# A change to a kernel

A Trainium2 kernel in raw Bass. Each change is traced through the code before it is run; then its result is given, and at the end why.

## The inputs

From the reference program:

~~~python
kernel_name = 'mk_adaln_attn_ffn_d1_seqx_r8_65ba74'
~~~

The reference program's inputs, by name, type and shape:

~~~text
x: float32 [4, 256, 256]
fside_BxSxS_0: float32 [4, 256, 256]
cond_512: float32 [4, 64]
L0_cond_w: float32 [256]
L0_cond_u: float32 [256]
L0_attn_Wq: float32 [256, 2048]
L0_attn_Wk: float32 [256, 512]
L0_attn_Wv: float32 [256, 512]
L0_attn_Wg: float32 [2048, 4]
L0_attn_Wd: float32 [512, 4]
L0_attn_Wo: float32 [2048, 256]
L0_cond2_w: float32 [256]
L0_cond2_u: float32 [256]
L0_ffn_gate_weight: float32 [64, 256]
L0_ffn_gate_up_weights: float32 [64, 256, 192]
L0_ffn_down_weights: float32 [64, 96, 256]
~~~

## The kernel

This version passes the check below. Parts that the changes do not touch are left out, as marked.

~~~python
from contextlib import ExitStack
import numpy as np
import concourse.bass as bass
from concourse import mybir
ALU = mybir.AluOpType
ACT = mybir.ActivationFunctionType
AX = mybir.AxisListType
F32 = mybir.dt.float32
F32R = mybir.dt.float32r
U32 = mybir.dt.uint32
I32 = mybir.dt.int32
SP_ENGINE = mybir.EngineType.SP
# ... lines 13 to 15 left out
P = 128
KIB = 1024
# ... lines 18 to 24 left out
def adaln_attn_ffn(nc, x_t, side_t, cond, wu_t, wq_l, wk_l, wv_l, wq_t, wv_t, wgd_l, wo_l, gw_t, experts, out):
    _, NB, CC, T = side_t.shape
    C = CC * P
    NT = NB * T
    NTB = NT // P
    TB = T // P
    HD = P
    H = wq_l.shape[2] // HD
    KV = wk_l.shape[2] // HD
    G = H // KV
    NE = gw_t.shape[2]
    EW = experts.shape[2]
    I2 = (EW - C) // CC
    I = I2 // 2
    TD = cond.shape[1]
    TOPK = 8
    SCALE = float(HD) ** -0.5
    NU = NB * KV
    RW = C + 4
    CAP = NT
    HALF = NT // 2
    R = P // 2
    MORE = P
    NMORE = CAP // R - 1
    NROW = 10
# ... lines 50 to 56 stand in the diff
    bias_d = nc.dram_tensor("bias_rows", [NB, KV, T], F32, kind="Internal").ap()
    empty_d = nc.dram_tensor("empty_rows", [NB, KV, T], F32, kind="Internal").ap()
    slot_d = nc.dram_tensor("slot_rows", [NE * CAP, RW], F32, kind="Internal").ap()
    pair_d = nc.dram_tensor("pair_rows", [NPAIR, C], F32, kind="Internal").ap()
    with ExitStack() as ctx:
        slab_base = [0]
        slab = ctx.enter_context(nc.sbuf_tensor("slab", [P, SLAB // 4], F32))
        base = nc.sbuf_base - SLAB
        def at(name, shape, off, dt=F32):
            return nc.alloc_sbuf_tensor_at(name, shape, dt, offset=base + off)
        def sem(name):
            return ctx.enter_context(nc.semaphore(name))
        ps = ctx.enter_context(nc.psum_tensor("ps", [P, 8, BANK], F32))
        o = 0
        def take(n):
            nonlocal o
            r = o
            o += n
            return r
# ... lines 76 to 101 left out
        gs = tiny("gs", [P, TB, KV])
# ... lines 103 to 136 left out
        wo_sb = at("wo_sb", [P, H, C], take(16 * KIB))
# ... lines 138 to 143 left out
        r3 = take(16 * KIB)
        row_off = take(3 * KIB)
        rows_off = [take(TOPK * RW * 4), r2 + 12 * KIB]
        spare = take(5 * KIB)
        assert o <= SLAB, o / KIB
        wT = at("wT", [P, H, C], r2)
        wvT = at("wvT", [P, KV, C], r2 + 16 * KIB)
# ... lines 151 to 164 left out
        lg0 = [at(f"lg0_{i}", [P, G, P], r3 + 6 * KIB * i) for i in range(2)]
        lg1 = [at(f"lg1_{i}", [P, G, T], r3 + 6 * KIB * i + 2 * KIB) for i in range(2)]
        oT = at("oT", [P, G, T], r3 + 12 * KIB)
        gmix = at("gmix", [KV, 2, C], row_off)
        brow = at("brow", [8, P], row_off + KIB + 512)
        bscan = at("bscan", [8, P], row_off + 2 * KIB)
        erow = at("erow", [8, P], row_off + 2 * KIB + 512)
        zero = at("zero", [P, RW], rows_off[0])
        rows = [at(f"rows{i}", [P, TOPK, RW], off) for i, off in enumerate(rows_off + [r3])]
# ... lines 174 to 176 left out
        rl, rrep, picked, rcomb, key = (at(n, [P, TB, NE], h0 + 2 * KIB + 512 * i)
                                        for i, n in enumerate(("rl", "rrep", "picked", "rcomb", "key")))
# ... lines 179 to 181 left out
        before = at("before", [P, 3, NE], row_off)
        e_base = at("e_base", [P, NE], row_off + 768)
        pair_slot = at("pair_slot", [P, NTB, TOPK], row_off + 1024, U32)
        rtop = at("rtop", [P, TB, TOPK], row_off + 1280)
        rmx = at("rmx", [P, TB], row_off + 1344)
        rs8 = at("rs8", [P, TB], row_off + 1376)
        ri8 = at("ri8", [P, TB], row_off + 1408)
        cond_b = at("cond_b", [P, NB * TD], k0)
        t_left, t_num, t_has = (at(n, [P, NE, NMORE], off) for n, off in (
            ("t_left", r1 + 12 * KIB), ("t_num", r1), ("t_has", h0)))
# ... lines 192 to 200 stand in the diff
        to_dump = at("to_dump", [P, (NE + MORE) // 2], take(384))
        dest = at("dest", [P, (NE + MORE) // 2], take(384), U32)
        assert o <= 24 * KIB
        o = spare
        t_off = at("t_off", [P, 2, MORE // 2], take(512), I32)
        t_rows = at("t_rows", [P, MORE], take(512), I32)
        aact = [at(f"aact{i}", [P, 2, I], off) for i, off in enumerate((aact0, take(2 * I * 4)))]
        row_size = (RW * 4 + 31) // 32 * 32
        xrow = [at(f"xrow{i}", [P, RW], take(row_size) if i < 3 else (i - 3) * row_size) for i in range(NROW)]
        assert (NROW - 3) * row_size <= 8 * KIB
# ... lines 211 to 217 stand in the diff
        ld_wgd, ld_wvt, ld_wtq = sem("ld_wgd"), sem("ld_wvt"), [sem(f"ld_wtq{i}") for i in range(4)]
        ld_cond, ld_wu, ld_gw, ld_wk, ld_wv, ld_wq, ld_wo = (
            sem(n) for n in ("ld_cond", "ld_wu", "ld_gw", "ld_wk", "ld_wv", "ld_wq", "ld_wo"))
        ident_ready = sem("ident_ready")
        gate_mix = sem("gate_mix")
        gmix_out, gmix_turned = sem("gmix_out"), sem("gmix_turned")
        gate_mix_out = sem("gate_mix_out")
        sig_ready = sem("sig_ready")
# ... lines 226 to 259 left out
        cols_read = sem("cols_read")
# ... lines 261 to 264 left out
        xt_done, xt_copied, gu_done, silu_done, act_ready, at_done, at_copied, dn_done, out_copied, dest_ready = (
            sem(n) for n in ("xt_done", "xt_copied", "gu_done", "silu_done", "act_ready", "at_done", "at_copied", "dn_done",
                             "out_copied", "dest_ready"))
        scattered = [sem(f"scattered{i}") for i in range(NOUT)]
# ... lines 269 to 282 left out
        job_no = {j: i for i, j in enumerate(jobs)}
# ... lines 284 to 289 left out
        def routed(u, step):
            return [b for b, r in enumerate(routed_from) if r + step == u]
# ... lines 292 to 297 left out
        def sent_in(u):
            return [t for t, r in enumerate(block_round) if r == u]
# ... lines 300 to 308 left out
        NDBL = len(SEQ)
        pair_ld = [[wts_ld[2 * r + h] for h in range(2)] for r in range(TOPK)]
        wts_landing = 16 * (PER // 2)
        pair_landing = wts_landing + 16
        GROUPS = [[d] for d in range(TOPK // 2)] + [[d, d + 1] for d in range(TOPK // 2, NDBL, 2)]
        NG = len(GROUPS)
        group_of = {d: g for g, ds in enumerate(GROUPS) for d in ds}
        FIRST_EXTRA = SEQ.index(FIXED)
# ... lines 317 to 322 stand in the diff
        late_two = free_scored + 7
        def two_kept(i):
            return wts[:, 2 * i * EW:2 * (i + 1) * EW].rearrange("p (e n) -> p e n", e=2)
# ... lines 326 to 332 stand in the diff
        def _(sp):
            by_batch = lambda a, b: a[:, :, b * T:(b + 1) * T]
            sp.dma_start(by_batch(vT, 0), side_t[:, 0]).then_inc(ld_side[0], 16)
            sp.dma_start(wu[:], wu_t).then_inc(ld_wu, 16)
            sp.dma_start(cond_b[:], cond.rearrange("(o b) d -> o (b d)", o=1).to_broadcast([P, NB * TD])).then_inc(ld_cond, 16)
            sp.dma_start(wgd_sb[:], wgd_l).then_inc(ld_wgd, 16)
            for i in range(KV):
                sp.dma_start(wT[:, i * G:(i + 1) * G], wq_t[:, i * G:(i + 1) * G]).then_inc(ld_wtq[i], 16)
# ... lines 341 to 350 left out
            for b in range(NB):
# ... lines 352 to 367 left out
                if b == 0:
                    sp.wait_ge(zeroed, 1)
                    first_rows = slot_d.rearrange("(e r) c -> r e c", e=NE)[0:R]
                    sp.dma_start(first_rows, zero[0:R].unsqueeze(1).to_broadcast([R, NE, RW])).then_inc(zeroed, 16)
            def load_two(i):
                sp.dma_start(two_kept(i), two_experts(i)).then_inc(wts_ld[2 * i // PER], 16)
            def load_rows(d, first):
                if d >= NROW:
                    sp.wait_ge(dest_ready, group_of[d - NROW] + 1)
                for h in range(2):
                    sp.dma_start(xrow[d % NROW][h * R:(h + 1) * R], slot_d[first[h], :]).then_inc(rows_ld[d % NROW], 16)
# ... lines 379 to 391 left out
            for d in range(NDBL):
# ... lines 393 to 398 left out
                if j < FIXED:
                    load_rows(d, [slice((2 * j + h) * CAP, (2 * j + h) * CAP + R) for h in range(2)])
                else:
# ... lines 402 to 404 left out
                    if m % AHEAD == 0:
                        _, r16 = nc.values_load_multi_w_load_instructions(
                            t_rows[0:1, 2 * m:2 * (m + AHEAD)], engines=[SP_ENGINE], min_val=0, max_val=NE * CAP - R,
# ... lines 408 to 410 left out
                    load_rows(d, [bass.ds(r, R) for r in base_of[m]])
            sp.wait_ge(dn_done, group_of[LAST_EXTRA] + 1)
            for r in range(TOPK):
                last = NDBL - TOPK // 2 + r // 2
                if r % 2 == 0:
                    for i in range(NOUT) if r == 0 else [last % NOUT]:
                        sp.wait_ge(scattered[i], 16 * len(range(i, last + 1, NOUT)))
# ... lines 418 to 430 left out
        def _(pool):
# ... lines 432 to 439 left out
            def cond_products(job):
# ... lines 441 to 443 left out
                nc.gpsimd.tensor_tensor(eukv[:], euk[:], vT[:, :, b * T:(b + 1) * T], ALU.mult).then_inc(cond_uv, 1)
# ... lines 445 to 455 left out
            def number_rows(t):
# ... lines 457 to 459 left out
                nc.gpsimd.iota(r[:, :, C + 1], pattern=[[NT, TOPK]], base=t, channel_multiplier=NTB,
# ... lines 461 to 463 left out
            def number_last_rows(t):
                r = rows[row_buf(t)]
                if t == LAST[1]:
                    pool.wait_ge(pt_done, 3 * NU)
                    nc.gpsimd.memset(r[:, :, C:RW], 0.0).then_inc(pad_set, 1)
# ... lines 469 to 471 left out
                nc.gpsimd.iota(r[:, :, C + 1], pattern=[[NT, TOPK]], base=t, channel_multiplier=NTB,
# ... lines 473 to 497 left out
            for u in range(NU):
# ... lines 499 to 511 left out
                if u == KV:
# ... lines 513 to 519 left out
                    nc.gpsimd.iota(i_off[:], pattern=[[R, NMORE]], base=R, channel_multiplier=0, allow_small_or_imprecise_dtypes=True)
                    nc.gpsimd.iota(ei_row[:], pattern=[[CAP, NE], [R, NMORE]], base=0, channel_multiplier=0,
# ... lines 522 to 527 left out
                    for r in rows[:2]:
                        nc.gpsimd.memset(r[:, :, C:RW], 0.0).then_inc(pad_set, 1)
# ... lines 530 to 538 left out
            number_last_rows(LAST[0])
            pool.wait_ge(ids_set, NTB)
            for j in range(TOPK):
                k = TOPK - 1 - j
                for i, t in enumerate(LAST):
                    pool.wait_ge(rows_x, t + 1)
                    pool.wait_ge(rows_w, TOPK * LAST[0] + 2 * j + i + 1)
                    nc.gpsimd.indirect_dma_start(
# ... lines 547 to 552 stand in the diff
                nc.gpsimd.indirect_dma_start(
                    out=pair_d, out_offset=bass.IndirectOffsetOnAxis(ap=dest[:, d:d + 1], axis=0),
                    in_=out_rows(d), in_offset=None, bounds_check=NPAIR - 1, oob_is_err=False).then_inc(scattered[d % NOUT], 16)
        @block.scalar
        def _(act):
            seq = [0]
            def link(ins):
                seq[0] += 1
                ins.then_inc(act_seq, 1)
                act.wait_ge(act_seq, seq[0])
            copy = lambda o_, i_, s=1.0: nc.scalar.activation(o_, i_, ACT.Copy, scale=s)
            def proj_hi_part(j):
# ... lines 565 to 568 left out
                if kind == "Q":
                    p3 = p.rearrange("p (m t) -> p m t", m=2)
                    copy(qh[:, 2 * h:2 * h + 2, :], p3[:, :, P:T], -SCALE)
                    copy(qf[:, 2 * h:2 * h + 2, :], p3[:, :, 0:P], -SCALE).then_inc(proj_hi, 1)
                elif kind == "K":
# ... lines 574 to 576 left out
                    copy(kf[:, 2 * h:2 * h + 2, :], p3[:, :, 0:P])
                    copy(kh[:, 2 * h:2 * h + 2, :], p3).then_inc(proj_hi, 1)
                elif kind == "V":
                    if h == 0:
                        copy(vf[i % 2][:, h, 0:BANK // 2], p[:, 0:BANK // 2]).then_inc(proj_hi, 1)
                    else:
                        copy(vf[i % 2][:, h, :], p)
                        copy(vh1[i % 2][:], p).then_inc(proj_hi, 1)
                elif kind == "G":
                    copy(gd[:], p[:, 0:TB * 2 * KV].rearrange("p (t e) -> p t e", t=TB)).then_inc(proj_hi, 1)
                    act.wait_ge(proj_lo, k + 1)
                    nc.scalar.activation(gs[:], ge[:], ACT.Exp).then_inc(gate_exp, 1)
                else:
                    if i > 0:
                        act.wait_ge(rows_stored, 32 * i)
                    copy(brow[:], p[0:8, 0:P]).then_inc(proj_hi, 1)
# ... lines 593 to 596 left out
            def h_hi_part(b):
                act.wait_ge(h_full, b + 1)
                copy(hh[:, b % 2], hf[:, b % 2]).then_inc(h_hi, 1)
            def normalise(u):
                act.wait_ge(recips, u + 1)
                for lg, c in ((lg0, 0), (lg1, G)):
                    for h in range(G):
                        t = lg[u % 2][:, h, :]
                        ins = copy(t, t, rinv[:, u % 2, c + h:c + h + 1])
# ... lines 606 to 633 left out
            def fill_rows(t):
# ... lines 635 to 640 left out
                copy(rows[row_buf(t)][:, :, 0:C], ps[:, turn_bank(t), 0:C].unsqueeze(1).to_broadcast([P, TOPK, C])).then_inc(rows_x, 1)
# ... lines 642 to 652 left out
            def wq_high(n):
                act.wait_ge(ld_wq, 16)
                w = slice(n * G * HD, (n + 1) * G * HD)
                copy(wqh[:, :, w], wq_raw[:, :, w]).then_inc(wq_hi, 1)
            act.wait_ge(gate_mix, 1)
            copy(gmix[:], ps[0:KV, 7, :].rearrange("p (s c) -> p s c", s=2)).then_inc(gmix_out, 1)
            act.wait_ge(gmix_turned, 1)
            copy(wgd[:].rearrange("p c (s n) -> p s c n", s=2),
# ... lines 661 to 663 left out
            for i, j in enumerate(first_projs[:4]):
# ... lines 665 to 676 left out
            for u in range(NU):
                n = u % KV
                early, late = round_parts(u)
                for i in range(3):
                    act.wait_ge(pt_done, 3 * u + i + 1)
                    copy(pt[i][:], ps[:, turned_bank[i], :]).then_inc(pt_copied, 1)
# ... lines 683 to 702 left out
                for i in range(2):
                    act.wait_ge(ot_done, 2 * u + i + 1)
                    copy(oT[:, :, i * P:(i + 1) * P], ps[:, 5 + i, :].rearrange("p (g q) -> p g q", g=G)).then_inc(ot_copied, 1)
# ... lines 706 to 724 left out
                        h_hi_part(jb)
            load_table(ACT.Sigmoid, 0)
            for i in range(TB):
                sig_block(i)
            load_table(ACT.Exp, 1)
            route_exp(NB - 1)
            for t in LAST:
                fill_rows(t)
# ... lines 733 to 748 stand in the diff
                act.wait_ge(dn_done, a + 1)
                act.wait_ge(dest_ready, a + 1)
                for x in GROUPS[a]:
                    if x >= NOUT:
                        act.wait_ge(scattered[x % NOUT], 16 * (x // NOUT))
# ... lines 754 to 760 stand in the diff
                    act.wait_ge(rows_ready, 1)
                nc.scalar.dma_start(two_kept(i), two_experts(i)).then_inc(wts_ld[2 * i // PER], 16)
            dn_off = {}
            def copy_down(g):
                for d in GROUPS[g]:
                    m = SEQ[d] - FIXED
                    if m < 0:
                        continue
                    if m == 0:
                        act.wait_ge(rows_ready, 1)
                        for i in range(LOADS):
                            act.wait_ge(wts_ld[i], wts_landing)
                        for i in range(3):
                            act.wait_ge(scattered[i], 16)
                    if m % AHEAD == 0:
                        _, o8 = nc.values_load_multi_w_load_instructions(
                            t_off[0:1, 1, m:m + AHEAD], engines=[ACT_ENGINE], min_val=0, max_val=(NE - 1) * EW,
                            skip_runtime_bounds_check_because="each is 0 or an expert's number times the width of its weights")
                        for k in range(AHEAD):
                            dn_off[m + k] = o8[k]
                    if m >= NCOPY:
                        act.wait_ge(dn_done, group_of[FIRST_EXTRA + m - NCOPY] + 1)
                    copy(copy_dn[m % NCOPY][0:I], wts[0:I, bass.ds(dn_off[m] + CC * I2, C)]).then_inc(dn_copied, 1)
            for k in range(NTB // 2):
# ... lines 785 to 801 stand in the diff
                        load_two(i)
                    next_two += 3
                elif g > 2:
                    for i in range(next_two, min(next_two + len(outs), FIXED)):
                        load_two(i)
                        next_two += 1
            for i in range(2):
                act.wait_ge(pe_folded, i + 1)
                copy(pairs[0][:, HB + 2 * i:HB + 2 * i + 2], ps[:, i, :].rearrange("p (b c) -> p b c", b=2)).then_inc(y_copied, 1)
        @block.vector
        def _(dve):
# ... lines 813 to 819 left out
            def cond_part(c, b, part):
# ... lines 821 to 830 left out
                elif part == 1:
                    dve.wait_ge(cond_exp, n + 1)
                    link(V.tensor_tensor(ekv[:], ek[:], v, ALU.mult))
                    for cc in range(CC):
                        dd = d(cc).to_broadcast([P, T])
                        V.tensor_tensor_scan(out=nf[:, cc, :], data0=dd, data1=ekv[:, cc, :], initial=0.0, op0=ALU.mult, op1=ALU.add)
                        ins = V.tensor_tensor_scan(out=df[:, cc, :], data0=dd, data1=ek[:, cc, :], initial=0.0, op0=ALU.mult, op1=ALU.add)
# ... lines 838 to 846 left out
                else:
                    dve.wait_ge(cond_sum, 2 * (n + 1))
                    if c == 0:
                        link(V.scalar_tensor_tensor(out=nf[:], in0=nf[:], scalar=ofac[:, b:b + 1], in1=df[:], op0=ALU.mult, op1=ALU.mult))
                        dve.wait_ge(sig_ready, b + 1)
                        V.tensor_tensor(hf[:, b % 2], nf[:], sig[:, :, b * T:(b + 1) * T], ALU.mult).then_inc(h_full, 1)
                    else:
                        link(V.scalar_tensor_tensor(out=sig[:, :, b * T:(b + 1) * T], in0=nf[:], scalar=ofac[:, b:b + 1], in1=df[:], op0=ALU.mult, op1=ALU.mult))
            def rev(a):
                return a[:, ::-1]
            def scan_back(c, b, cc):
                dd = decay[:, c, cc, b:b + 1].to_broadcast([P, T])
                V.tensor_tensor_scan(out=rev(nb_[:, cc, 0:T]), data0=dd, data1=rev(ekv[:, cc, :]), initial=0.0, op0=ALU.mult, op1=ALU.add)
                return V.tensor_tensor_scan(out=rev(db_[:, cc, 0:T]), data0=dd, data1=rev(ek[:, cc, :]), initial=0.0, op0=ALU.mult, op1=ALU.add)
            def join_scans(c, b, scanned):
                link(scanned)
                for cc in range(CC):
                    dd = decay[:, c, cc, b:b + 1]
                    V.scalar_tensor_tensor(out=nf[:, cc, :], in0=nb_[:, cc, 1:T + 1], scalar=dd, in1=nf[:, cc, :], op0=ALU.mult, op1=ALU.add)
                    ins = V.scalar_tensor_tensor(out=df[:, cc, :], in0=db_[:, cc, 1:T + 1], scalar=dd, in1=df[:, cc, :], op0=ALU.mult, op1=ALU.add)
# ... lines 867 to 870 left out
            def proj_lo_part(j):
# ... lines 872 to 875 left out
                if kind == "Q":
                    s_ = slice(2 * h, 2 * h + 2)
                    V.scalar_tensor_tensor(out=ql[:, s_, :], in0=p.rearrange("p (m t) -> p m t", m=2)[:, :, P:T], scalar=-SCALE,
                                           in1=f32(qh[:, s_, :]), op0=ALU.mult, op1=ALU.subtract).then_inc(proj_lo, 1)
# ... lines 880 to 888 left out
                elif kind == "G":
                    V.tensor_scalar(ge[:], gd[:, :, 0:KV], -1.0, SIG_CAP, ALU.mult, ALU.min).then_inc(proj_lo, 1)
                    dve.wait_ge(gate_exp, i + 1)
                    link(V.tensor_scalar(gs[:], gs[:], 1.0, None, ALU.add))
                    link(V.reciprocal(gs[:], gs[:]))
                    link(V.scalar_tensor_tensor(out=gs[:], in0=gs[:], scalar=FLT_MIN, in1=gs[:], op0=ALU.is_ge, op1=ALU.mult))
                    link(V.tensor_tensor(gb[:], gs[:], gd[:, :, KV:2 * KV], ALU.mult))
                    link(V.scalar_tensor_tensor(out=gs[:], in0=gb[:], scalar=FLT_MIN, in1=gb[:], op0=ALU.is_ge, op1=ALU.mult))
                    link(V.tensor_scalar(gb[:], gs[:], FLT_MIN, -BIG, ALU.is_ge, ALU.mult))
                    V.scalar_tensor_tensor(out=bneg[:].rearrange("p n t -> p t n"), in0=gb[:], scalar=BIG, in1=gs[:],
                                           op0=ALU.add, op1=ALU.subtract).then_inc(bias_ready, 1)
                else:
# ... lines 901 to 905 left out
                    V.tensor_scalar(erow[:], bscan[:], BIG / 2, 1.0 / T, ALU.is_ge, ALU.mult).then_inc(empty_ready, 1)
# ... lines 907 to 919 left out
            def row_sums(u):
                dve.wait_ge(exps, 3 * u + 3)
                link(V.scalar_tensor_tensor(out=rsum[:, u % 2, 0:G], in0=mneg[:, u % 2, 0:G], scalar=float(T - P) / BIG,
                                            in1=rsum[:, u % 2, 0:G], op0=ALU.mult, op1=ALU.add))
# ... lines 924 to 926 left out
            def route_h(b):
                dve.wait_ge(sig2_ready, b + 1)
                s_ = slice(b * T, (b + 1) * T)
                V.tensor_tensor(vT[:, :, s_], vT[:, :, s_], sig[:, :, s_], ALU.mult).then_inc(h2_full, 1)
# ... lines 931 to 934 left out
            def route_pick(b):
# ... lines 936 to 948 left out
                link(V.tensor_tensor(rrep[:], rl[:], picked[:], ALU.mult))
                link(V.tensor_reduce(rs8[:], rrep[:], AX.X, ALU.add))
                link(V.reciprocal(ri8[:], rs8[:]))
                link(V.tensor_tensor(rcomb[:], rrep[:], wide(ri8[:]), ALU.mult))
            def route_key(b):
# ... lines 954 to 957 left out
                link(V.tensor_tensor(key[:], key[:], picked[:], ALU.mult))
# ... lines 959 to 964 left out
            def route_rows(n):
# ... lines 966 to 971 left out
                for k in range(TOPK):
                    V.scalar_tensor_tensor(out=hit[:, k, :], in0=key[:, t, :], scalar=ktop[:, n, k:k + 1], in1=rcomb[:, t, :],
                                           op0=ALU.is_equal, op1=ALU.mult, accum_out=rows[n % 2][:, k, C:C + 1]).then_inc(rows_w, 1)
# ... lines 975 to 982 left out
            link(V.tensor_scalar(dfac[:], tf[:], 0.5, 0.5, ALU.mult, ALU.add))
            V.tensor_scalar(ofac[:], tf[:], 0.2, 0.8, ALU.mult, ALU.add)
            for c in range(2):
                for cc in range(CC):
                    ins = V.tensor_scalar(decay[:, c, cc, :], dfac[:], edec[:, c, cc:cc + 1], None, ALU.mult)
# ... lines 988 to 991 left out
            for acc, scanned in ((df, db_), (nf, nb_)):
                for cc in range(CC):
                    ins = V.scalar_tensor_tensor(out=acc[:, cc, :], in0=scanned[:, cc, 1:T + 1], scalar=decay[:, 0, cc, 0:1],
                                                 in1=acc[:, cc, :], op0=ALU.mult, op1=ALU.add)
# ... lines 996 to 1019 left out
            for u in range(NU):
# ... lines 1021 to 1060 left out
                if u == NU - 1:
                    dve.wait_ge(out_done, NB)
                    xs = xT[:, :, b * T:(b + 1) * T]
                    link(V.tensor_tensor(xs, ps[:, 7, :].rearrange("p (m t) -> p m t", m=CC), xs, ALU.add))
                elif n == KV - 1:
                    dve.wait_ge(out_done, b + 1)
                    xs = xT[:, :, b * T:(b + 1) * T]
                    V.tensor_tensor(xs, ps[:, 7, :].rearrange("p (m t) -> p m t", m=CC), xs, ALU.add).then_inc(x_added, 1)
# ... lines 1069 to 1085 left out
            def add_block(i):
                dve.wait_ge(out_done, NB + i + 1)
                xs = xT[:, :, last_cols(i)]
                V.tensor_tensor(xs, ps[:, i, 0:CC * P].rearrange("p (m t) -> p m t", m=CC), xs, ALU.add).then_inc(x_added, 1)
            def h2_block(i):
                dve.wait_ge(sig2_ready, NB + i)
                s_ = last_cols(i)
                V.tensor_tensor(vT[:, :, s_], vT[:, :, s_], sig[:, :, s_], ALU.mult).then_inc(h2_full, 1)
# ... lines 1094 to 1097 left out
            def slots_block(i):
# ... lines 1099 to 1102 left out
                link(V.tensor_tensor(key[:, i, :], key[:, i, :], picked[:, i, :], ALU.mult))
                link(V.max(ktop[:, LAST[i], :], key[:, i, :]))
                link(V.tensor_scalar(pair_slot[:, LAST[i], :], ktop[:, LAST[i], :], -1.0, None, ALU.add))
            def last_hit(m):
# ... lines 1107 to 1110 left out
                V.scalar_tensor_tensor(out=hit[:, m % TOPK, :], in0=key[:, i, :], scalar=ktop[:, n, k:k + 1], in1=rcomb[:, i, :],
                                       op0=ALU.is_equal, op1=ALU.mult, accum_out=rows[row_buf(n)][:, k, C:C + 1]).then_inc(rows_w, 1)
# ... lines 1113 to 1128 left out
            link(V.tensor_scalar(upper[:], iota_p[:], float(R), float(R), ALU.is_ge, ALU.mult))
            link(V.tensor_tensor(row_in[:], iota_p[:], upper[:], ALU.subtract))
            link(V.tensor_scalar(row_back[:], row_in[:], -1.0, float(R - 1), ALU.mult, ALU.add))
# ... lines 1132 to 1134 left out
            part = lambda h: slice(h * R, (h + 1) * R)
# ... lines 1136 to 1138 left out
            link(V.tensor_scalar(to_dump[:, 0:FIXED], valid[:, 0:FIXED], 1.0, dump_p[:, 0:1], ALU.is_lt, ALU.mult))
            V.tensor_tensor(t_left[:], cnt.unsqueeze(2).to_broadcast([P, NE, NMORE]),
                            i_off[:].unsqueeze(1).to_broadcast([P, NE, NMORE]), ALU.subtract).then_inc(cols_read, 1)
            dve.wait_ge(cols_read, 1)
            def tile_table(step):
                if step == 0:
                    V.tensor_scalar(t_num[:], t_left[:], float(R), None, ALU.min)
                    link(V.tensor_scalar(t_has[:], t_left[:], 0.0, None, ALU.is_gt))
                elif step == 1:
                    V.tensor_tensor_scan(out=flat(t_left[:]), data0=ones[:, 0:1].to_broadcast([P, NE * NMORE]), data1=flat(t_has[:]),
                                         initial=0.0, op0=ALU.mult, op1=ALU.add)
                    link(V.tensor_tensor(ei_row[:], t_num[:], ei_row[:], ALU.add))
                    link(V.tensor_tensor(t_left[:], t_left[:], t_has[:], ALU.mult))
                elif step < 5:
                    of = (ei_row, t_num, ei_off)[step - 2]
                    link(V.scalar_tensor_tensor(out=flat(t_has[:]), in0=flat(t_left[:]), scalar=tile_no[:, 0:1], in1=flat(of[:]),
                                                op0=ALU.is_equal, op1=ALU.mult, accum_out=t_cols[:, step - 2:step - 1]))
                    if step == 4:
                        V.tensor_copy(t_has[:, 0, 0:1], t_cols[:, 0:1]).then_inc(cols_ready, 1)
                else:
# ... lines 1159 to 1165 left out
                    V.tensor_scalar(to_dump[:, FIXED:FIXED + EXTRA], valid[:, FIXED:FIXED + EXTRA], 1.0, dump_p[:, 0:1], ALU.is_lt,
                                    ALU.mult).then_inc(cols_read, 1)
            def copy_turned_rows(g):
                n = len(GROUPS[g])
                dve.wait_ge(xt_done, g + 1)
                if g >= len(xg):
                    dve.wait_ge(gu_done, g - len(xg) + 1)
                V.tensor_copy(xg[g % len(xg)][:, 0:n].rearrange("p k a t -> p (k a t)"), ps[:, g % 2, 0:n * C]).then_inc(xt_copied, 1)
            def find_rows(g):
                if GROUPS[g][0] == FIRST_EXTRA:
                    dve.wait_ge(cols_read, 2)
                for d in GROUPS[g]:
                    j = SEQ[d]
                    V.tensor_copy(wcol[:, d:d + 1], xrow[d % NROW][:, C:C + 1])
                    ins = V.scalar_tensor_tensor(out=dest[:, d:d + 1], in0=xrow[d % NROW][:, C + 1:C + 2], scalar=valid[:, j:j + 1],
                                                 in1=to_dump[:, j:j + 1], op0=ALU.mult, op1=ALU.add)
                ins.then_inc(dest_ready, 1)
            def weigh(u):
                dve.wait_ge(silu_done, u + 1)
# ... lines 1185 to 1192 stand in the diff
                for d in GROUPS[g]:
                    m = SEQ[d] - FIXED
                    if m < 0:
                        continue
                    if m == 0:
                        dve.wait_ge(rows_ready, 1)
                        for i in range(LOADS):
                            dve.wait_ge(wts_ld[i], wts_landing)
                    if m % AHEAD == 0:
                        _, o8 = nc.values_load_multi_w_load_instructions(
                            t_off[0:1, 1, m:m + AHEAD], engines=[DVE_ENGINE], min_val=0, max_val=(NE - 1) * EW,
                            skip_runtime_bounds_check_because="each is 0 or an expert's number times the width of its weights")
                        for k in range(AHEAD):
                            gu_off[m + k] = o8[k]
                    if m >= NCOPY:
                        dve.wait_ge(gu_done, group_of[FIRST_EXTRA + m - NCOPY] + 1)
# ... lines 1209 to 1224 stand in the diff
                    tile_table(0)
                    tile_table(1)
                elif g == 1:
                    tile_table(2)
                    tile_table(3)
                elif g == 2:
                    tile_table(4)
            for r in range(TOPK):
# ... lines 1233 to 1238 left out
        def _(pe):
# ... lines 1240 to 1243 left out
            T_ = lambda o_, i_, n=P: nc.tensor.transpose(o_, i_, ident[0:n, 0:n])
            pe.wait_ge(ld_wgd, 16)
            for m in range(H):
                if m % G == 0:
                    pe.wait_ge(ld_wtq[m // G], 16)
                nc.tensor.matmul(ps[0:KV, 7, 0:C], wgd_sb[:, m, :], wT[:, m, :], start=(m == 0), stop=(m == H - 1))
            pe.wait_ge(ld_wvt, 16)
            for m in range(KV):
                ins = nc.tensor.matmul(ps[0:KV, 7, C:2 * C], wgd_sb[:, H + m, :], wvT[:, m, :], start=(m == 0), stop=(m == KV - 1))
# ... lines 1253 to 1255 left out
            for j in range(2 * CC):
                ins = T_(ps[:, 6, j * KV:(j + 1) * KV], gmix[:, j // CC, j % CC * P:(j % CC + 1) * P], KV)
            ins.then_inc(gmix_turned, 1)
            def proj(j):
# ... lines 1260 to 1273 left out
                elif kind == "B":
                    pe.wait_ge(bias_ready, b + 1)
                    ins = T_(p[0:8, 0:P], bneg[:].rearrange("p n t -> p (n t)"))
# ... lines 1277 to 1325 left out
            def turn_probs(u):
                for i in range(3):
# ... lines 1328 to 1332 left out
                    for h in range(G):
                        src = lg0[u % 2][:, h, :] if i == 0 else lg1[u % 2][:, h, (i - 1) * P:i * P]
                        ins = T_(ps[:, turned_bank[i], h * P:(h + 1) * P], src)
# ... lines 1336 to 1408 left out
            def turn_block(t, u):
# ... lines 1410 to 1412 left out
                for cc in range(CC):
                    ins = T_(ps[:, turn_bank(t), cc * P:(cc + 1) * P], vT[:, cc, t * P:(t + 1) * P])
# ... lines 1415 to 1449 left out
            def turn_tokens(src, k, done):
                for t in range(2):
                    for cc in range(CC):
                        ins = T_(ps[:, 6 + k % 2, (t * CC + cc) * P:(t * CC + cc + 1) * P],
# ... lines 1454 to 1457 left out
            for i, t in enumerate(LAST):
# ... lines 1459 to 1467 left out
            pe.wait_ge(cols_read, 1)
            pe.wait_ge(x2_copied, NTB // 2)
            off_of = {}
            def turn_rows(g):
                if g >= 2:
                    pe.wait_ge(xt_copied, g - 1)
                for k, d in enumerate(GROUPS[g]):
                    pe.wait_ge(rows_ld[d % NROW], 32 * (d // NROW + 1))
                    for cc in range(CC):
                        ins = T_(ps[:, g % 2, (k * CC + cc) * P:(k * CC + cc + 1) * P], xrow[d % NROW][:, cc * P:(cc + 1) * P])
# ... lines 1478 to 1489 stand in the diff
                    m = SEQ[d] - FIXED
                    if m == 0:
                        pe.wait_ge(rows_ready, 1)
                        for i in range(LOADS):
                            pe.wait_ge(wts_ld[i], wts_landing)
                    if 0 <= m and m % AHEAD == 0:
                        _, o8 = nc.values_load_multi_w_load_instructions(
                            t_off[0:1, 0, m:m + AHEAD], engines=[PE_ENGINE], min_val=0, max_val=(NE - 1) * EW,
                            skip_runtime_bounds_check_because="each is 0 or an expert's number times the width of its weights")
# ... lines 1499 to 1506 stand in the diff
                        pe.wait_ge(wts_ld[2 * j // PER], wts_landing)
                    else:
                        m = j - FIXED
                        pe.wait_ge(gu_copied, m + 1)
                    for cc in range(CC):
                        for h in range(2):
                            if j < FIXED:
                                w = (2 * j + h) * EW + cc * I2
                                moving = wts[:, w:w + I2]
                            elif h == 0:
# ... lines 1517 to 1523 stand in the diff
                pe.wait_ge(at_copied, a + 1)
                if a >= 2:
                    pe.wait_ge(out_copied, a - 1)
                for k, d in enumerate(GROUPS[a]):
                    j = SEQ[d]
                    if j >= FIXED:
                        m = j - FIXED
                        pe.wait_ge(dn_copied, m + 1)
                    for h in range(2):
                        if j < FIXED:
                            w = (2 * j + h) * EW + CC * I2
                            moving = wts[0:I, w:w + C]
                        elif h == 0:
                            moving = wts[0:I, bass.ds(off_of[m] + CC * I2, C)]
                        else:
                            moving = copy_dn[m % NCOPY][0:I, :]
                        ins = nc.tensor.matmul(ps[h * R:(h + 1) * R, 6 + a % 2, k * C:(k + 1) * C], aT[a % 2][0:I, k, h * R:(h + 1) * R], moving,
                                               start=True, stop=True)
                ins.then_inc(dn_done, 1)
# ... lines 1543 to 1563 stand in the diff
            for r in range(-1, TOPK):
                if r >= 0:
                    pe.wait_ge(pair_ld[r][1], pair_landing)
                for i in range(2):
                    terms = x2tm if r < 0 else pairs[r]
                    ins = nc.tensor.matmul(ps[:, i, :], ident[:], terms[:, HB + 2 * i:HB + 2 * i + 2].rearrange("p b c -> p (b c)"),
                                           start=(r < 0), stop=(r == TOPK - 1))
                    if r == TOPK - 1:
# ... lines 1572 to 1591 left out
def kernel(**inputs):
# ... lines 1593 to 1609 left out
    for i, (shape, dtype) in enumerate(_OUTS):
# ... lines 1611 to 1615 left out
~~~

## The check

Each version is built for the chip and then run in the instruction-level simulator with its race detector on. The run must end, and the outputs must be finite and agree with the reference within bounds. A version can fail by a data race, a semaphore race, a deadlock, NaN or inf, wrong values, a read of memory that it has not written, or a refusal by the build. The simulator fills memory that was never written with NaN and refuses most reads of bytes that still belong to an earlier tile. The race detector takes semaphore waits and drains, with what follows from them, as order. Queue order serves between TensorE's matmuls and transposes, except in the row-tile case below; on another engine it does not order a compute instruction's write after an earlier compute instruction's read, whatever the distance. It also counts as data races, when nothing orders them, two engines on one PSUM bank and 32-partition quadrant, reads included; two matmuls from different row tiles of one tiling mode into one bank and quadrant; and two Pool instructions in which different Q7 cores both read or both write the same 16 partitions, the cores being counted from each operand's start partition. A wait on an engine's compute instruction covers its earlier compute instructions. Most reads of SBUF or PSUM bytes last written under another tensor's name are refused, padding included.

## Change 1, to the kernel above

~~~diff
--- before.py
+++ after.py
@@ -50,7 +50,7 @@
     NCOPY = 4
     LOADS = 16
     PER = NE // LOADS
-    NOUT = 6
+    NOUT = 8
     NPAIR = NT * TOPK
     assert C == 256 and T == 256 and G == 4 and NTB == 8 and TOPK == 8
     assert NE + (NT * TOPK - NE) // R <= NE + MORE and NE % (2 * LOADS) == 0
@@ -192,9 +192,9 @@
         wts = at("wts", [P, NE * EW], w_off)
         x2tm = at("x2tm", [P, NTB, C], 8 * KIB)
         o = 16 * KIB
-        xg = [at(f"xg{i}", [P, 2, CC, P], off) for i, off in enumerate((take(2 * KIB), take(2 * KIB), r3 + 10 * KIB, rows_off[0] + NOUT * KIB))]
+        xg = [at(f"xg{i}", [P, 2, CC, P], off) for i, off in enumerate((take(2 * KIB), take(2 * KIB), r3 + 10 * KIB, rows_off[0] + (NOUT - 2) * KIB))]
         wcol = at("wcol", [P, (NE + MORE) // 2], take(384))
-        sact = at("sact", [P, 2, I], take(2 * I * 4))
+        sact = [at(f"sact{i}", [P, 2, I], off) for i, off in enumerate((take(2 * I * 4), row_off + 2 * KIB))]
         aact0 = take(2 * I * 4)
         aT = [at(f"aT{i}", [P, 2, P], off) for i, off in enumerate((take(KIB), r3 + 15 * KIB))]
         valid = at("valid", [P, (NE + MORE) // 2], take(384))
@@ -211,7 +211,7 @@
         copy_gu = [at(f"copy_gu{i}", [P, CC * I2], r3 + i * CC * I2 * 4) for i in range(NCOPY)]
         copy_dn = [at(f"copy_dn{i}", [P, C], r3 + NCOPY * CC * I2 * 4 + i * KIB) for i in range(NCOPY)]
         assert o <= spare + 5 * KIB
-        eout = at("eout", [P, NOUT, C], rows_off[0])
+        eout_pair = [at(f"eout{i}", [P, 2, C], off) for i, off in enumerate([rows_off[0] + 2 * i * KIB for i in range(NOUT // 2 - 1)] + [row_off])]
         eout_first = at("eout_first", [P, 3, C], r3 + 12 * KIB)
         pairs = [at(f"pairs{r}", [P, NTB, C], w_off + 8 * KIB * r) for r in range(TOPK)]
         ld_side, ld_x = [sem(f"ld_side{b}") for b in range(NB)], sem("ld_x")
@@ -317,6 +317,7 @@
         LAST_EXTRA = FIRST_EXTRA + EXTRA - 1
         ROUNDS = [[g] for g in range(TOPK // 2)] + [[g, g + 1] for g in range(TOPK // 2, NG, 2)]
         NR = len(ROUNDS)
+        round_of = {g: r for r, gs in enumerate(ROUNDS) for g in gs}
         TABLE_AT = 5
         IDLE = (5, 2, 3, 2)
         AHEAD = 8
@@ -326,7 +327,13 @@
         def two_experts(i):
             return experts[2 * i:2 * i + 2].rearrange("e p n -> p e n")
         def out_rows(d):
-            return eout_first[:, d] if d < 3 else eout[:, d % NOUT]
+            return eout_first[:, d] if d < 3 else eout_pair[d % NOUT // 2][:, d % 2]
+        PLAIN = 8
+        def gu_bank(u):
+            return 2 + u % 2 if u < PLAIN else (5, 2, 3)[(u - PLAIN) % 3]
+        def gu_before(u):
+            return u - 2 if u < PLAIN else u - 3
+        PACED = range(TOPK // 2, NR - 3)
         block = ctx.enter_context(nc.Block())
         HB = NTB // 2
         @block.sync
@@ -547,6 +554,9 @@
                         out=slot_d, out_offset=bass.IndirectOffsetOnAxis(ap=pair_slot[:, t, k:k + 1], axis=0),
                         in_=rows[row_buf(t)][:, k, :], in_offset=None).then_inc(last_sent[j], 16)
             for d in range(NDBL):
+                r = round_of[group_of[d]]
+                if r in PACED and group_of[d] == ROUNDS[r][0]:
+                    pool.wait_ge(dn_done, ROUNDS[r + 1][-1] + 1)
                 pool.wait_ge(out_copied, group_of[d] + 1)
                 if d >= NOUT:
                     pool.wait_ge(scattered[d % NOUT], 16 * (d // NOUT))
@@ -733,16 +743,16 @@
             load_table(ACT.Silu, 2)
             def copy_turned(a):
                 n = len(GROUPS[a])
-                act.wait_ge(at_done, a + 1)
+                act.wait_ge(at_done, ROUNDS[round_of[a]][-1] + 1)
                 if a >= 2:
                     act.wait_ge(dn_done, a - 1)
-                copy(aT[a % 2][0:I, 0:n, :], ps[0:I, 4 + a % 2, 0:n * P].rearrange("p (k t) -> p k t", k=n)).then_inc(at_copied, 1)
+                copy(aT[a % 2][0:I, 0:n, :], ps[0:I, 4, a % 2 * 2 * P:(a % 2 * 2 + n) * P].rearrange("p (k t) -> p k t", k=n)).then_inc(at_copied, 1)
             def silu(u):
                 n = len(GROUPS[u])
                 act.wait_ge(gu_done, u + 1)
-                if u >= 1:
-                    act.wait_ge(act_ready, u)
-                nc.scalar.activation(sact[:, 0:n, :], ps[:, 2 + u % 2, 0:n * I2].rearrange("p (k i) -> p k i", k=n)[:, :, 0:I],
+                if u >= 2:
+                    act.wait_ge(act_ready, u - 1)
+                nc.scalar.activation(sact[u % 2][:, 0:n, :], ps[:, gu_bank(u), 0:n * I2].rearrange("p (k i) -> p k i", k=n)[:, :, 0:I],
                                      ACT.Silu).then_inc(silu_done, 1)
             def copy_out(a):
                 d, n = GROUPS[a][0], len(GROUPS[a])
@@ -754,7 +764,7 @@
                 if n == 1:
                     copy(out_rows(d), ps[:, 6 + a % 2, 0:C]).then_inc(out_copied, 1)
                 else:
-                    copy(eout[:, d % NOUT:d % NOUT + n, :], ps[:, 6 + a % 2, 0:n * C].rearrange("p (k c) -> p k c", k=n)
+                    copy(eout_pair[d % NOUT // 2][:], ps[:, 6 + a % 2, 0:n * C].rearrange("p (k c) -> p k c", k=n)
                          ).then_inc(out_copied, 1)
             def load_two(i):
                 if i == free_kept:
@@ -785,17 +795,17 @@
                 act.wait_ge(x2_turned, k + 1)
                 copy(x2tm[:, 2 * k:2 * k + 2, :], ps[:, 6 + k % 2, :].rearrange("p (t c) -> p t c", t=2)).then_inc(x2_copied, 1)
             next_two = late_two
-            for g in range(NR + 2):
+            for g in range(NR + 3):
                 us = ROUNDS[g - 1] if 1 <= g <= NR else []
-                outs = ROUNDS[g - 2] if g >= 2 else []
-                for a in outs:
-                    copy_turned(a)
+                outs = ROUNDS[g - 2] if 2 <= g < NR + 2 else []
                 for u in us:
                     silu(u)
                 for a in outs:
+                    copy_turned(a)
+                for a in outs:
+                    copy_down(a)
+                for a in ROUNDS[g - 3] if g >= 3 else []:
                     copy_out(a)
-                for u in us:
-                    copy_down(u)
                 if g == 2:
                     act.wait_ge(last_sent[TOPK - 1], 16 * len(LAST))
                     for i in range(next_two, next_two + 3):
@@ -1185,8 +1195,8 @@
                 if u >= 2:
                     dve.wait_ge(at_done, u - 1)
                 for k, d in enumerate(GROUPS[u]):
-                    ins = V.scalar_tensor_tensor(out=aact[u % 2][:, k, :], in0=sact[:, k, :], scalar=wcol[:, d:d + 1],
-                                                 in1=ps[:, 2 + u % 2, k * I2 + I:(k + 1) * I2], op0=ALU.mult, op1=ALU.mult)
+                    ins = V.scalar_tensor_tensor(out=aact[u % 2][:, k, :], in0=sact[u % 2][:, k, :], scalar=wcol[:, d:d + 1],
+                                                 in1=ps[:, gu_bank(u), k * I2 + I:(k + 1) * I2], op0=ALU.mult, op1=ALU.mult)
                 ins.then_inc(act_ready, 1)
             gu_off = {}
             def copy_gate_up(g):
@@ -1209,16 +1219,16 @@
                     V.tensor_copy(copy_gu[m % NCOPY][:], wts[:, bass.ds(gu_off[m], CC * I2)]).then_inc(gu_copied, 1)
             for g in range(NR + 1):
                 ins_ = ROUNDS[g] if g < NR else []
-                for x in ins_:
-                    copy_turned_rows(x)
-                    find_rows(x)
                 us = ROUNDS[g - 1] if g else []
                 for k in range(max(len(us), len(ins_))):
+                    if k < len(ins_):
+                        copy_turned_rows(ins_[k])
+                        copy_gate_up(ins_[k])
                     if k < len(us):
                         dve.wait_ge(dest_ready, us[k] + 1)
                         weigh(us[k])
-                    if k < len(ins_):
-                        copy_gate_up(ins_[k])
+                for x in ins_:
+                    find_rows(x)
                 if g == TABLE_AT:
                     tile_table(5)
                 if g == 0:
@@ -1478,12 +1488,10 @@
                 ins.then_inc(xt_done, 1)
             def turn_act(a):
                 pe.wait_ge(act_ready, a + 1)
-                if a >= 2:
-                    pe.wait_ge(at_copied, a - 1)
-                if a == TABLE_AT:
-                    pe.wait_ge(cols_read, 2)
+                if a == ROUNDS[round_of[a]][0] and a:
+                    pe.wait_ge(at_copied, a)
                 for k in range(len(GROUPS[a])):
-                    ins = T_(ps[0:I, 4 + a % 2, k * P:(k + 1) * P], aact[a % 2][:, k, :])
+                    ins = T_(ps[0:I, 4, (a % 2 * 2 + k) * P:(a % 2 * 2 + k + 1) * P], aact[a % 2][:, k, :])
                 ins.then_inc(at_done, 1)
             def gate_up(u):
                 for d in GROUPS[u]:
@@ -1499,8 +1507,10 @@
                         for k in range(AHEAD):
                             off_of[m + k] = o8[k]
                 pe.wait_ge(xt_copied, u + 1)
-                if u >= 2:
-                    pe.wait_ge(act_ready, u - 1)
+                if u == PLAIN:
+                    pe.wait_ge(cols_read, 2)
+                if gu_before(u) >= 0:
+                    pe.wait_ge(act_ready, gu_before(u) + 1)
                 for k, d in enumerate(GROUPS[u]):
                     j = SEQ[d]
                     if j < FIXED:
@@ -1517,7 +1527,7 @@
                                 moving = wts[:, bass.ds(off_of[m] + cc * I2, I2)]
                             else:
                                 moving = copy_gu[m % NCOPY][:, cc * I2:(cc + 1) * I2]
-                            ins = nc.tensor.matmul(ps[h * R:(h + 1) * R, 2 + u % 2, k * I2:(k + 1) * I2],
+                            ins = nc.tensor.matmul(ps[h * R:(h + 1) * R, gu_bank(u), k * I2:(k + 1) * I2],
                                                    xg[u % len(xg)][:, k, cc, h * R:(h + 1) * R], moving, start=(cc == 0), stop=(cc == CC - 1))
                 ins.then_inc(gu_done, 1)
             def down(a):
@@ -1543,21 +1553,22 @@
             def keep_clock(n):
                 for _ in range(n):
                     nc.tensor.matmul(ps[:, 5, :], ident[:], x2tm[:, 0:2, :].rearrange("p t c -> p (t c)"), start=True, stop=True)
-            for g in range(NR + 2):
-                outs = ROUNDS[g - 2] if g >= 2 else []
+            for g in range(NR + 3):
                 if g < len(IDLE):
                     keep_clock(IDLE[g])
-                for x in ROUNDS[g] if g < NR else []:
-                    turn_rows(x)
-                for a in outs:
+                xs = ROUNDS[g] if g < NR else []
+                us = ROUNDS[g - 1] if 1 <= g <= NR else []
+                for k in range(max(len(xs), len(us))):
+                    if k < len(xs):
+                        turn_rows(xs[k])
+                    if k < len(us):
+                        gate_up(us[k])
+                for a in ROUNDS[g - 2] if 2 <= g < NR + 2 else []:
                     turn_act(a)
-                for u in ROUNDS[g - 1] if 1 <= g <= NR else []:
-                    gate_up(u)
-                for a in outs:
+                for a in ROUNDS[g - 3] if g >= 3 else []:
                     down(a)
                 if g == TABLE_AT:
                     pe.wait_ge(cols_ready, 1)
-                    pe.wait_ge(at_copied, g - 1)
                     for k in range(3):
                         ins = T_(ps[:, 5, k * P:(k + 1) * P], t_cols[:, k:k + 1].to_broadcast([P, P]))
                     ins.then_inc(cols_turned, 1)
~~~

### Trace

1. The diff by hunk.
- `NOUT` goes 6 → 8, so there are two more `scattered` semaphores.
- `xg[3]` is at `rows_off[0] + (NOUT-2)*KIB`. `sact` becomes two buffers, the second at `row_off + 2 KIB`.
- `eout` becomes four `eout_pair` buffers, the last at `row_off`.
- `round_of`, `gu_bank`, `gu_before`, `PLAIN` and `PACED` are new, and `out_rows` follows the pairs.
- Pool: a `dn_done` wait is added for paced rounds.
- ACT: `copy_turned` uses halves of bank 4, `silu` has two buffers, `copy_out` comes a round later, and the round is reordered.
- DVE: `weigh` uses the new bank, and `find_rows` moves to the end of the round.
- PE: `turn_act` waits change, `gate_up` waits on `cols_read` at u=8, turning and gate_up interleave, `down` comes a round later, and the `at_copied` wait before the column transposes goes.

2. Numbers. `(NE+MORE)//2` floats in 384 bytes gives NE=64, FIXED=32. NDBL is taken as 96, from EXTRA=64; that line is left out. Groups 0..3 hold one double each, and groups 4..49 hold two. Rounds 0..3 hold one group each, round 4 = [4,5], round 5 = [6,7], and so on to NR=27.

3. SBUF space. `xg[3]` stays at rows_off[0]+6 KiB, and pairs 0..2 fill 0..6 KiB. `eout_pair[3]` is 2*256*4 = 2048 bytes in row_off+0..2048. `sact[1]` starts at 2048 in a 3072-byte region. Since `xg[2]` at r3+10 KiB must clear copy_dn, 4*CC*I2*4 + 4 KiB ≤ 10 KiB gives I2 ≤ 192, so `sact[1]` takes at most 768 bytes. It fits.

4. Are old contents of row_off still in use? `pair_slot` (1024..1280) is the offset table of the last Pool scatters. `eout_pair[3]` is first written for d=6, group 5, by `copy_out` at ACT g=7. ACT passed `act.wait_ge(last_sent[TOPK - 1], ...)` at g=2. The SP waits on the other `last_sent` entries are in left-out lines, but those scatters feed the slot_d rows that SP loads. `bscan`/`erow` under `sact[1]` belong to the attention phase. `before`/`e_base` feed tables finished before groups start, as far as printed; any table-step-5 read ends before cols_read 2, which PE awaits at u=8 (g=7) ahead of `down(5)`, and `copy_out(5)` waits on that down. Closed on the printed lines.

5. Output slots. d=3 writes `eout_pair[1][:,1]`, d=4,5 pair 2, d=6,7 pair 3, d=8,9 pair 0. Group 7 (d=10,11) rewrites pair 1 and waits scattered[2] and scattered[3] ≥ 16, so d=3's scatter is finished. At d=12, scattered[4] ≥ 16 covers d=4. Names match between writer and scatter. At the end, last=92 gives i=4: len(range(4,93,8))=12, and i=5: 11; d=93 can raise scattered[5] only past Pool's own wait for 176. The counts hold.

6. Gate-up banks. u=0..7 alternate 2,3; u=8→5, 9→2, 10→3, 11→5. Previous holder of bank 2 before u=9 is u=6, and `gu_before(9)=6` gives act_ready 7. u=10 waits 8, covering u=7. For u=8, bank 5 was last written by keep_clock and the column transposes on PE, and its reader is covered by `pe.wait_ge(cols_read, 2)`. For u=11, act_ready 9 covers u=8. `weigh(u)` waits silu_done, so ACT and DVE do not share the bank and act_ready covers both readers.

7. Bank 4. Even a uses columns 0..255, odd a 256..511. Could PE write one half while ACT reads the other? `copy_turned` waits `at_done` for the last group of the round, and the first `turn_act` of the next round waits at_copied ≥ a, every earlier copy. For a=5 the guard taken at a=4 suffices. No collision.

8. Column transposes at g=5. The dropped at_copied wait protected bank 5 from ACT reads of odd turned groups; ACT no longer reads bank 5 there before u=8. The dropped TABLE_AT wait in turn_act is replaced by the one at u=8.

9. Middle trip for deadlock, g with new groups n,n+1. PE runs turn_rows(n), gate_up(n-2), turn_rows(n+1), gate_up(n-1), turn_act(n-4), (n-3), down(n-6), (n-5). The turn_rows waits need xt_copied n-1 and n, from DVE g-1. gate_up needs weigh(n-5) and weigh(n-4), also earlier. turn_act needs act_ready up to n-2 (DVE g-1) and at_copied n-4 (ACT g-1). down needs copies from ACT g-1, dn_copied from ACT g-1, and out_copied n-6 from ACT g-1. So PE round g needs nothing from DVE or ACT round g.

10. DVE in that round: copy_gate_up(n) may need gate_up(n-2) and weigh(n-2) needs turn_act(n-4), both PE round g, which can finish. ACT: silu(n-1) needs weigh(n-3), DVE g-1; copy_turned(n-3) and copy_down need down(n-5), PE round g. No cycle. SP row loads wait dest_ready of five groups back, set in DVE round g-2.

11. DVE now meets the `wts_ld` wait of the first extra before `weigh(us[0])`. Could ACT need that weigh before issuing remaining loads? ACT round g uses weighs up to n-3 and PE round g, and `load_two(free_kept)` also `rows_ready`, which DVE sets at the end of round `TABLE_AT`, before the first extra's round, so it reaches its `load_two` calls without it. How many loads remain then depends on free_scored, which is left out; the per-round pace is unchanged.

12. Pool pacing. Round 4's scatters (d=4..7) wait dn_done 8, i.e. down(7), PE g=8. That needs out_copied 6, from copy_out(5) at ACT g=7. The first copy_out that needs d=4 is group 8, ACT g=9. In general copy_out of round r needs scatters of r-2, which need downs of r-1, which need copy_outs of r-2. This closes. The last paced round is 23 and waits for round 24.

13. Buffers. sact[u%2]: act_ready u-1 covers weigh(u-2). aact: at_done u-1. aT: dn_done a-1. xrow: dest_ready follows copy_turned_rows, which waited xt_done. wcol: dest_ready before weigh.

14. Edges. g=0: DVE copies group 0, then find_rows, then the table steps. g=3 is the first down and copy_out. g=28 has copy_turned for round 26, g=29 its down and copy_out; `outs` is guarded by g<NR+2. Operands are legal: PSUM is only `in1` in weigh, and bank slices end at 512.

15. Register lifetime on PE lengthens, with offsets held about eight doubles until down. How registers are recycled is not visible, a remaining risk.

16. Riskiest access: `eout_pair[3]` over `pair_slot`, closed by the last_sent wait and the row-load chain. Second is bank 5 at u=8, closed by `pe.wait_ge(cols_read, 2)`. No fault was found; the forecast is a pass, with residual doubt over hidden row_off users and load pacing.

Verdict before the run: it passes the check (chance of passing: 80 in 100).

### Result

The version passed the check. It also gave the right result on a Trainium2 chip.

## Why change 1 passed

A near version failed with a data race:

~~~text
PsumBankConflict: PSUM bank conflict (core 0): PE WRITE(ps) and the earlier Activation READ(ps) both use PSUM bank 4, partitions 0-31, and nothing orders them: the earlier instruction is Activation instruction #500 and engine PE is only synchronized with Activation instructions through #499.
Prior Instruction I-3103 : ACT Activation wait:S[at_done]>=1 out=[dt.float32@aT0_164_set:[[256, 96], [1, 128]]] in=[dt.float32@ps_set+2048:[[4096, 96], [1, 128]], 0, 1, 0] func=ActivationFunctionType.Copy  update:S[at_copied]++1
[cut]
~~~

From that version to this one:

~~~diff
--- before.py
+++ after.py
@@ -744,5 +744,5 @@
             def copy_turned(a):
                 n = len(GROUPS[a])
-                act.wait_ge(at_done, a + 1)
+                act.wait_ge(at_done, ROUNDS[round_of[a]][-1] + 1)
                 if a >= 2:
                     act.wait_ge(dn_done, a - 1)
@@ -1489,6 +1489,6 @@
             def turn_act(a):
                 pe.wait_ge(act_ready, a + 1)
-                if a >= 2:
-                    pe.wait_ge(at_copied, a - 1)
+                if a == ROUNDS[round_of[a]][0] and a:
+                    pe.wait_ge(at_copied, a)
                 for k in range(len(GROUPS[a])):
                     ins = T_(ps[0:I, 4, (a % 2 * 2 + k) * P:(a % 2 * 2 + k + 1) * P], aact[a % 2][:, k, :])
~~~

The most exposed place is PSUM bank 4. The change puts even and odd groups in two halves of it, and disjoint columns of one bank and quadrant still collide: the Trainium skill's PSUM page says so, and the message applies the same rule.

The near version ran `turn_act` with `at_copied` awaited only for `a >= 2`, and then only to `a - 1`. The named read waits `S[at_done]>=1` and writes `aT0`, so it is `copy_turned(0)`. The PE write is not named in the part shown. On the printed lines it can only be `turn_act(1)`, which had no `at_copied` wait: every later `turn_act` waits for at least `at_copied` 1, and nothing else printed writes bank 4 after `turn_act(0)`. Its `act_ready` wait reaches ACT through `silu(1)`, issued just before `copy_turned(0)`. That fits "only synchronized with Activation instructions through #499".

Here `pe.wait_ge(at_copied, a)` at the first group of each round after the first makes `turn_act(1)` wait for that copy. In paired rounds the second group needs the other line: `copy_turned(4)` waits `at_done` 6, so it reads only after `turn_act(5)` has written. `turn_act(6)` then waits `at_copied` 6. Either line dropped alone was not run.

The trace in hindsight. The forecast was right. Step 7 decided it: it put both halves in one bank and closed the write after a copy and the copy before its round's last write with the two lines that the near version lacks.

One false detail: step 10, "set in DVE round g-2", holds for group n+1 only. For group n, five groups back is n-5, in round g-3. Both are earlier, so no cycle follows.

Step 2 took `EXTRA`=64 from a left-out line; steps 4 and 11 leaned on left-out `last_sent` waits and `free_scored`. The pass settles the `row_off` reuse, load pacing and step 15's register doubt for the simulator; the chip run gave the right result too.

To carry over. When a change packs two groups' PSUM tiles into halves of one bank, check every write of one half against reads of the other by another engine, the first group and the second of a pair included.
